# A change to a kernel

A Trainium2 kernel in Tile. Each change is traced through the code before it is run; then its result is given, and at the end why.

## The inputs

The reference program's inputs, by name, type and shape:

~~~text
L0_attn_x: float32 [1, 4096, 256]
L0_attn_Wq: float32 [256, 256]
L0_attn_bq: float32 [256]
L0_attn_Wk: float32 [256, 256]
L0_attn_bk: float32 [256]
L0_attn_Wv: float32 [256, 256]
L0_attn_bv: float32 [256]
L0_attn_Wo: float32 [256, 256]
L0_attn_bo: float32 [256]
L0_attn_dp_w1: float32 [256, 128]
L0_attn_dp_b1: float32 [128]
L0_attn_ln_g: float32 [128]
L0_attn_ln_b: float32 [128]
L0_attn_dp_w2: float32 [128, 1]
L0_attn_dp_b2: float32 [1]
L0_attn_g_w1: float32 [1, 16]
L0_attn_g_b1: float32 [16]
L0_attn_g_w2: float32 [16, 1]
L0_attn_g_b2: float32 [1]
L0_ffn_w_shared_in: float32 [256, 512]
L0_ffn_w_shared_out: float32 [256, 256]
L0_ffn_w1_shared: float32 [256, 512]
L0_ffn_w2: float32 [8, 256, 256]
L0_ffn_w_gate: float32 [256, 8]
L0_ffn_gate_bias: float32 [8]
L0_c: float32 [1, 256]
L0_wmod: float32 [256, 1536]
L1_attn_Wq: float32 [256, 256]
L1_attn_Wk: float32 [256, 256]
L1_attn_Wv: float32 [256, 256]
L1_attn_Wb: float32 [256, 4]
L1_attn_Wgamma: float32 [256, 4]
L1_attn_rot_logit: float32 [4]
L1_attn_conv_q: float32 [256, 4]
L1_attn_conv_k: float32 [256, 4]
L1_attn_conv_v: float32 [256, 4]
L1_attn_o_norm_w: float32 [64]
L1_attn_Wo: float32 [256, 256]
L1_attn_frac_conv_w: float32 [4, 256, 2]
L1_attn_frac_gate_w: float32 [256, 1]
L1_attn_frac_gate_b: float32 [1]
L1_attn_mixer_norm_w: float32 [256]
L1_ffn_weight_q: int8 [256, 256]
L1_ffn_weight_scale: float32 [256]
L1_ffn_bias: float32 [256]
L1_c: float32 [1, 256]
L1_wmod: float32 [256, 1536]
~~~

## The kernel

This version passes the check below. Parts that the changes do not touch are left out, as marked.

~~~python
from contextlib import ExitStack
import concourse.bass as bass
import concourse.tile as tile
from concourse import mybir
from concourse._compat import with_exitstack
F32 = mybir.dt.float32
F32R = mybir.dt.float32r
BF16 = mybir.dt.bfloat16
I8 = mybir.dt.int8
I32 = mybir.dt.int32
AF = mybir.ActivationFunctionType
ALU = mybir.AluOpType
AX = mybir.AxisListType
PSUM = bass.MemoryType.PSUM
P = 128
S = 4096
C = 256
NT = S // P
NB = S // 512
MASKED = -1e30
LN_EPS = 1e-5
V_N = 16 * 17 + 15
AHEAD = 4
HIGH = -4096
ROUND = 12582912.0
K_ID = 0
K_ONE = K_ID + P
K_RANK = K_ONE + 1
K_N = K_RANK + 8
C_QK = 0
C_KQ = C_QK + P
C_N = C_KQ + P
D_INC = 0
D_CH = D_INC + P
D_EYE = D_CH + 4
D_N = D_EYE + 16 * 32
LEAD = 26
RATE = 14 / 15
KEPT = 9
def _constants():
    import numpy as np
    i = np.arange(P)
    a, b = i[:, None], i[None, :]
    chunk = (a // 32) == (b // 32)
    k = np.zeros((P, K_N), np.float32)
    k[:, K_ID : K_ID + P] = np.eye(P)
    k[:, K_ONE] = (i % 32) == 16
    k[:, K_RANK : K_RANK + 8] = 8 - np.arange(8)
    causal = np.zeros((P, C_N), np.float32)
    causal[:, C_QK : C_QK + P] = np.where(b > a, MASKED, 0.0)
    causal[:, C_KQ : C_KQ + P] = np.where(a > b, MASKED, 0.0)
    delta = np.zeros((P, D_N), np.float32)
    delta[:, D_INC : D_INC + P] = chunk & (a <= b)
    delta[:, D_CH : D_CH + 4] = ((i[:, None] // 32) == np.arange(4)[None, :]) / 32.0
    eye = np.eye(32, dtype=np.float32)
    for e in range(2):
        delta[64 * e : 64 * e + 64, D_EYE:] = eye[e::2].reshape(1, -1)
    f = np.float32
    freq = f(1.0) / f(10000.0) ** (np.arange(0, 64, 2, dtype=f) / f(64))
    ang = np.arange(S, dtype=f)[:, None] * freq[None, :]
    trig = np.concatenate([np.cos(ang), np.sin(ang)], axis=1).astype(f)
    return {"const_k": k, "const_causal": causal, "const_delta": delta, "const_trig": trig}
def _straightest(low, high):
    path, n = [float(low[0])], len(low) - 1
    while len(path) <= n:
        x, y = len(path) - 1, path[-1]
        least, most, at_least, at_most = -1e9, 1e9, n, n
        for z in range(x + 1, n + 1):
            a, b = (low[z] - y) / (z - x), (high[z] - y) / (z - x)
# ... lines 70 to 83 left out
class _Net:
    def __init__(self, ctx, tc, a, out):
        self.ctx, self.tc, self.nc, self.a, self.out = ctx, tc, tc.nc, a, out
        self.n = 0
    def t(self, pool, shape, tag, dt=F32, bufs=None):
        self.n += 1
        more = {} if bufs is None else {"bufs": bufs}
        return pool.tile(shape, dt, tag=tag, name=f"{tag}_{self.n}", **more)
    def rows(self, pool, vec, n, tag):
        t = self.t(pool, [P, n], tag)
        self.nc.sync.dma_start(out=t, in_=vec.partition_broadcast(P))
        return t
    def cols(self, pool, vec, n, tag):
        t = self.t(pool, [P, n], tag)
        self.nc.sync.dma_start(out=t, in_=vec.rearrange("(k p) -> p k", p=P))
        return t
    def weight(self, pool, w, n, tag):
        t = self.t(pool, [P, 2, n], tag)
        self.nc.sync.dma_start(out=t, in_=w.rearrange("(k p) n -> p k n", p=P))
        return t
    def power(self, pool, src, n, tag):
        r = self.t(pool, [P, n], tag)
        self.nc.gpsimd.tensor_tensor(r, src, self.mhalf[:, 0:n], ALU.pow)
        return r
    def mm(self, out, lhsT, rhs, start=True, skip=False):
        self.tc.keep_in_program_order(
            self.nc.tensor.matmul(out, lhsT, rhs, start=start, stop=True, skip_group_check=skip)
        )
    def setup(self):
        nc, a = self.nc, self.a
        self.const = cp = self.ctx.enter_context(self.tc.tile_pool(name="const", bufs=1))
        self.k = self.t(cp, [P, K_N], "k")
        nc.sync.dma_start(out=self.k, in_=a["const_k"])
        self.ident = self.k[:, K_ID : K_ID + P]
        self.identb = self.t(cp, [P, P], "identb", BF16)
        nc.vector.tensor_copy(self.identb, self.ident)
        self.mhalf = self.t(cp, [P, 8], "mhalf")
        nc.vector.memset(self.mhalf, -0.5)
    def modulations(self, wp, pp):
        nc = self.nc
        wms, scbs = [], []
        for layer in range(2):
# ... lines 126 to 129 left out
            scb = self.o[:, 24 + layer, :].rearrange("p (k q) -> p k q", k=2)
            self.dv(nc.vector.tensor_copy(scb, sc.unsqueeze(2).to_broadcast([P, 2, P])))
            scbs.append(scb)
            rows = self.o[:, 12 * layer : 12 * layer + 12, :].rearrange("p n c -> p (n c)")
            wms.append(rows.rearrange("p (k n) -> p k n", k=2))
        eye = self.ident.unsqueeze(1)
        self.mods = [{}, {}]
        def load(layer, two):
            cols = slice(512 * two, 512 * two + 512)
            src = self.a[f"L{layer}_wmod"].rearrange("(k p) n -> p k n", p=P)
            nc.sync.dma_start(out=wms[layer][:, :, cols], in_=src[:, :, cols])
        def made(layer, two):
            m, cp = self.mods[layer], self.const
            ps = self.t(pp, [P, 512], "ps")
            for k in range(2):
                self.mma(ps, scbs[layer][:, k, :], wms[layer][:, k, 512 * two : 512 * two + 512], k, 2)
            for n, name in enumerate((("sa", "ca"), ("ga", "sb"), ("cb", "gb"))[two]):
                row = ps[:, C * n : C * n + C]
                if name[0] == "g":
                    self.signed(m, name, row, layer)
                    continue
                col = self.t(cp, [P, 2], f"{name}{layer}")
                own = self.o[:, 26, :].rearrange("p (k q) -> p k q", k=2)
                self.dv(
                    nc.vector.tensor_tensor(
                        own, row.rearrange("p (k q) -> p k q", q=P), eye.to_broadcast([P, 2, P]), ALU.mult
                    )
                )
                self.dv(nc.vector.tensor_reduce(col, own, AX.X, ALU.add))
                if name[0] == "c":
                    self.dv(nc.vector.tensor_scalar(col, col, 1.0, None, ALU.add))
                m[name] = col
                if layer == 1 and name in ("sb", "cb"):
                    wide = self.t(cp, [P, C], f"{name}r")
                    self.dv(nc.vector.tensor_scalar(wide, row, 1.0 if name == "cb" else 0.0, None, ALU.add))
                    m[name + "r"] = wide
        return load, made
    def signed(self, m, name, row, layer):
        nc = self.nc
        g, sign, ng = (self.o[:, n, :] for n in (27, 28, 29))
        self.dv(nc.vector.tensor_copy(g, row))
        self.dv(nc.vector.tensor_scalar(sign, g, 0.0, 2.0, ALU.is_ge, ALU.mult))
        self.dv(nc.vector.tensor_scalar(sign, sign, -1.0, None, ALU.add))
        self.dv(nc.vector.tensor_scalar(ng, g, -1.0, 0.25, ALU.mult, ALU.max))
        self.dv(nc.vector.tensor_tensor(ng, ng, g, ALU.max))
        m[name] = self.t(self.const, [P, C], f"{name}{layer}")
        self.dv(nc.vector.tensor_tensor(m[name], sign, ng, ALU.mult))
    def attention(self):
        nc, tc, a = self.nc, self.tc, self.a
        ap_ = self.ctx_attn
        self.vall = self.t(ap_, [P, NT, V_N], "vall")
        self.kts = [[self.t((self.hp, ap_)[i], [P, S], f"kt{i}{p}", F32R) for p in range(2)] for i in range(2)]
        self.causal = self.t(ap_, [P, C_N], "causal", BF16)
        nc.gpsimd.dma_start(out=self.causal, in_=a["const_causal"])
        dp = self.ctx.enter_context(tc.tile_pool(name="halves", bufs=1, space=bass.MemoryType.DRAM))
        self.kd = self.t(dp, [3 * C, S], "kd")
        self.qd = self.t(dp, [3 * C, S], "qd")
        self.masks = []
        for at in (C_QK, C_KQ):
            self.masks.append(self.t(ap_, [P, 4, P], f"mask{at}", BF16))
        self.mxs = [self.t(ap_, [P, 4, 4, 2 + NB], f"mx{i}") for i in range(2)]
        for m in self.mxs:
            nc.gpsimd.memset(m, MASKED)
        steps = [(0, T) for T in range(4)]
        for g in range(3):
            steps += [(g, 7), (g + 1, 0), (g, 6), (g + 1, 1), (g, 5), (g, 4), (g + 1, 2), (g + 1, 3)]
        self.steps = steps + [(3, T) for T in (7, 6, 5, 4)]
        with ExitStack() as c:
            e = c.enter_context
            self.qp = e(tc.tile_pool(name="q", bufs=AHEAD))
            self.rowp = e(tc.tile_pool(name="rowp", bufs=2))
            self.ps_m = e(tc.tile_pool(name="ps_m", bufs=2, space=PSUM))
            self.order_maxima()
            self.attn_inputs()
            self.pexp = e(tc.tile_pool(name="pexp", bufs=10))
            self.small = e(tc.tile_pool(name="asmall", bufs=2))
            self.early = e(tc.tile_pool(name="early", bufs=2))
            self.ps_e = e(tc.tile_pool(name="ps_e", bufs=3, space=PSUM))
            self.ps_o = e(tc.tile_pool(name="ps_o", bufs=1, space=PSUM))
            self.interleave()
    def order_maxima(self):
        steps = self.steps
        self.halves_of = [2 * (4 * T + 3) for _, T in steps]
        order = []
        for k, n in enumerate(self.halves_of):
            order += [(k, False)] * 3 + ([(k - 1, True)] if k else []) + [(k, False)] * (n - 3)
        order.append((len(steps) - 1, True))
        self.order = order
        self.need = [order.index((k, True)) + 1 for k in range(len(steps))]
        self.first = [order.index((k, False)) for k in range(len(steps))] + [len(order)]
        self.streams, self.q, self.done = {}, {}, 0
    def ahead(self, upto):
        while self.done < upto:
            k, _ = self.order[self.done]
            if k not in self.streams:
                self.streams[k] = iter(self.maxima(*self.steps[k], k))
            next(self.streams[k])()
            self.done += 1
    def interleave(self):
# ... lines 229 to 232 left out
        for k in range(len(steps)):
            for at in range(max(start[k] - 4, 0), len(low)):
                low[at] = max(low[at], need[k])
            for at in range(start[k], start[k + 1] + 1):
                loaded = k + AHEAD - (k > 0 and at < start[k] + 4)
                high[at] = min(high[at], first[min(loaded, len(steps))])
        pace = _straightest(low, [max(h, l) for h, l in zip(high, low)])
        self.load_keys(1)
        values, tail = None, None
        later, count = [], 0
        for i, (g, T) in enumerate(steps):
# ... lines 244 to 253 left out
            for n, (logits, made) in enumerate(self.weighted(g, T)):
                for half in range(2):
                    logits[half]()
                    ahead(round(pace[start[i] + 2 * n + half + 1]))
                    if half and tail is not None:
                        tail()
                        tail = None
                    if values is not None:
                        tail = values(half) or tail
                values = made
# ... lines 264 to 270 left out
    def load_keys(self, g, b=None):
        cols = slice(0, S) if b is None else slice(512 * b, 512 * (b + 1))
        for h in range(4):
            pair, par = divmod(h, 2)
            r = 48 * (4 * g + h)
            self.nc.sync.dma_start(
                out=self.kts[g % 2][pair][64 * par : 64 * par + 48, cols].bitcast(F32),
                in_=self.kd[r : r + 48, cols],
            )
    def load_queries(self, g, T):
        cols = slice(512 * T, 512 * (T + 1))
        qs = [self.t(self.qp, [P, 512], f"q{pair}", F32R) for pair in range(2)]
        for h in range(4):
            pair, par = divmod(h, 2)
            r = 48 * (4 * g + h)
            self.nc.sync.dma_start(
                out=qs[pair][64 * par : 64 * par + 48, :].bitcast(F32), in_=self.qd[r : r + 48, cols]
            )
        self.q[g, T] = qs
    def attn_inputs(self):
        nc, tc, a = self.nc, self.tc, self.a
        gate = self.t(self.ctx_attn, [P, NT], "gate")
        with tc.tile_pool(name="aw", bufs=1) as wp, tc.tile_pool(name="ain", bufs=2) as ip, tc.tile_pool(
            name="aps", bufs=4, space=PSUM
        ) as pp:
            xs = a["L0_attn_x"].rearrange("o (n p) c -> p (o n) c", p=P)
            x4s, chains = {}, {}
            def load_block(b):
                x4s[b] = self.t(ip, [P, 4, C], "x4")
                nc.sync.dma_start(out=x4s[b], in_=xs[:, 4 * b : 4 * b + 4, :])
# ... lines 301 to 330 left out
            def small_weights():
                self.dv(nc.vector.tensor_tensor(gbias, db2, gw1, ALU.mult))
                self.dv(nc.vector.tensor_tensor(gbias, gbias, gb1, ALU.add))
                self.dv(nc.vector.tensor_copy(w2b, w2.to_broadcast([P, 16])))
                self.dv(nc.vector.tensor_scalar(bq, bq, 0.25, None, ALU.mult))
            def moments(x, n, tag):
                st = self.t(ip, [P, n, 6], tag + "st")
                mv = self.t(ip, [P, n, 2], tag + "mv")
                for s in range(n):
                    self.dv(nc.vector.bn_stats(st[:, s, :], x[:, s, :]))
                for s in range(n):
                    self.dv(nc.vector.bn_aggr(mv[:, s, :], st[:, s, :]))
                ve = self.t(ip, [P, n], tag + "ve")
                self.dv(nc.vector.tensor_scalar(ve, mv[:, :, 1], LN_EPS, None, ALU.add))
                rs = self.t(ip, [P, n], tag + "rs")
                self.dv(nc.gpsimd.tensor_tensor(rs, ve, self.mhalf[:, 0:n], ALU.pow))
                return mv, rs
            def applied(x, n, mv, rs, tag):
                nm = self.t(ip, [P, n], tag + "nm")
                self.dv(nc.vector.scalar_tensor_tensor(nm, mv[:, :, 0], -1.0, rs, ALU.mult, ALU.mult))
                for s in range(n):
                    nc.scalar.activation(
                        x[:, s, :], x[:, s, :], AF.Identity, bias=nm[:, s : s + 1], scale=rs[:, s : s + 1]
                    )
            def block_moments(b):
                if b < NB:
                    chains[b] = moments(x4s[b], 4, "a")
            def block_applied(b):
                if b < NB:
                    applied(x4s[b], 4, *chains.pop(b), "a")
            def block(b):
                m, x4 = self.mods[0], x4s.pop(b)
                cols = slice(512 * b, 512 * (b + 1))
                hT = self.t(ip, [P, 2, 512], "hT")
                more = {}
                def by_channel(k):
                    ps = self.t(pp, [P, 512], "ps")
                    for s in range(4):
                        self.tp(ps[:, s * P : (s + 1) * P], x4[:, s, k * P : (k + 1) * P], self.ident)
                    nc.scalar.activation(
                        hT[:, k, :], ps, AF.Identity, bias=m["sa"][:, k : k + 1], scale=m["ca"][:, k : k + 1]
                    )
                def drift():
                    ph = self.t(pp, [P, 4, P], "ps")
                    for s in range(4):
                        for k in range(2):
                            self.mma(ph[:, s, :], hT[:, k, s * P : (s + 1) * P], w1[:, k, :], k, 2)
                    more["hd"] = hd = self.t(ip, [P, 4, P], "hd")
                    self.dv(nc.vector.tensor_tensor(hd, ph, b1.unsqueeze(1).to_broadcast([P, 4, P]), ALU.add))
                    more["moments"] = moments(hd, 4, "d")
                def drift_applied():
                    applied(more["hd"], 4, *more["moments"], "d")
                def drift_by_channel():
                    pt = self.t(pp, [P, 512], "ps")
                    for s in range(4):
                        self.tp(pt[:, s * P : (s + 1) * P], more["hd"][:, s, :], self.ident)
                    more["gel"] = gel = self.t(ip, [P, 512], "gel")
                    nc.scalar.activation(gel, pt, AF.Gelu, bias=lnb, scale=lng)
                def drifted():
                    pd = self.t(pp, [16, 512], "ps")
                    self.mm(pd, w2b, more["gel"])
                    more["g16"] = g16 = self.t(ip, [16, 512], "g16", bufs=1)
                    nc.scalar.activation(g16, pd, AF.Gelu, bias=gbias, scale=gw1)
                def gates():
                    pg = self.t(pp, [P, 4], "ps")
                    for s in range(4):
                        self.mm(pg[:, s : s + 1], more["g16"][:, s * P : (s + 1) * P], gw2)
                    self.dv(nc.vector.tensor_copy(glog[:, 4 * b : 4 * b + 4], pg))
                def halves(dst, w, bias, scale, kinds, ch):
                    ps = self.t(pp, [P, 512], "ps")
                    for k in range(2):
                        self.mma(ps, w[:, k, ch * P : (ch + 1) * P], hT[:, k, :], k, 2)
                    full = self.t(ip, [P, 512], "full")
                    nc.scalar.activation(full, ps, AF.Identity, bias=bias[:, ch : ch + 1], scale=scale)
                    high = self.t(ip, [P, 512], "high")
                    self.dv(
                        nc.vector.tensor_scalar(high.bitcast(I32), full.bitcast(I32), HIGH, None, ALU.bitwise_and)
                    )
                    nc.gpsimd.tensor_tensor(full, full, high, ALU.subtract)
                    rows = dst[3 * P * ch : 3 * P * (ch + 1), cols].rearrange("(c i) n -> c i n", i=3)
                    for i, of in kinds:
                        nc.sync.dma_start(out=rows[:, i, :], in_=(high, full)[of])
                def keys(ch):
                    halves(self.kd, wk, bk, 1.0, ((0, 0), (1, 1), (2, 0)), ch)
                def queries(ch):
                    halves(self.qd, wq, bq, 0.25, ((0, 0), (1, 0), (2, 1)), ch)
# ... lines 417 to 432 left out
                    [lambda: by_channel(0)],
                    [lambda: by_channel(1)],
                    [drift],
                    [lambda: keys(0), drift_applied],
                    [lambda: keys(1), lambda: self.load_keys(0, b)],
                    [drift_by_channel, lambda: block_moments(b + 1)],
                    [lambda: queries(0)],
                    [drifted, lambda: block_applied(b + 1)],
                    [lambda: queries(1), lambda: b < AHEAD and self.load_queries(*self.steps[b])],
                    [gates],
                    [lambda: weighed(0), lambda: b + 2 < NB and load_block(b + 2)],
                    [lambda: weighed(1)],
                ]
            self.dv(nc.vector.memset(self.kts[0][0].bitcast(F32), 1.0))
            block_moments(0)
            made(0, 0)
            block_applied(0)
            small_weights()
            for four, at in zip(self.masks, (C_QK, C_KQ)):
                self.dv(nc.scalar.copy(four, self.causal[:, at : at + P].unsqueeze(1).to_broadcast([P, 4, P])))
            self.dv(nc.gpsimd.memset(self.kts[0][1].bitcast(F32), 1.0))
            ones = self.vall[:, :, 0 : 16 * 17].rearrange("p n (h d) -> p n h d", d=17)[:, :, :, 16]
            nc.gpsimd.memset(ones, 1.0)
            nc.gpsimd.memset(self.vall[:, :, 16 * 17 :], 1.0)
            others = [lambda: made(0, 1), lambda: made(0, 2)] + [lambda t=t: made(1, t) for t in range(3)]
            slots, total = 12 * (NB - 1), self.first[AHEAD]
            for b in range(NB):
                if b == 1:
                    for kt in self.kts[1]:
                        self.dv(nc.gpsimd.memset(kt.bitcast(F32), 1.0))
                for n, parts in enumerate(block(b)):
                    for f in parts:
                        f()
                    if b == 0 and n >= 3 and others:
                        others.pop(0)()
                    due = total * max(12 * (b - 1) + n + 1, 0) // slots
                    self.ahead(min(due, self.first[min(max(b - (n < 4), 0), AHEAD)]))
            nc.scalar.activation(gate, glog, AF.Tanh, bias=gb2)
            for n in range(NT):
                v = self.values(n)
                nc.gpsimd.tensor_scalar(v, v, gate[:, n : n + 1], 1.0, ALU.mult, ALU.mult)
    def values(self, n):
        return self.vall[:, n, 0 : 16 * 17].rearrange("p (h d) -> p h d", d=17)[:, :, 0:16]
    def maxima(self, g, T, k):
        nc = self.nc
        kts, qs = self.kts[g % 2], self.q[g, T]
        mx = self.mxs[k % 2]
        pieces = []
        def add(pair, tiles, reduced, masked=False):
            ps = []
            def piece():
                ps.append(self.t(self.ps_m, [P, 2, 512], "m"))
                if masked:
                    for par in range(2):
                        self.mm(
                            ps[0][:, par, :], self.identb, self.masks[0].rearrange("p s k -> p (s k)"), skip=True
                        )
                for s, at, lo, w in tiles:
                    for par in range(2):
                        rows = slice(64 * par, 64 * par + 48)
                        self.mm(
                            ps[0][:, par, at : at + w],
                            qs[pair][rows, s * P : (s + 1) * P],
                            kts[pair][rows, lo : lo + w],
                            start=not masked,
                            skip=masked,
                        )
                reduced(ps[0])
            pieces.append(piece)
        def largest(pair, s, at, w, col):
            def reduced(ps):
                self.dv(
                    nc.vector.tensor_reduce(
                        mx[:, 2 * pair : 2 * pair + 2, s, col], ps[:, :, at : at + w], AX.X, ALU.max
                    )
                )
            return reduced
        def diagonal(pair):
            def reduced(ps):
                self.dv(
                    nc.vector.tensor_reduce(
                        mx[:, 2 * pair : 2 * pair + 2, :, 0],
                        ps.rearrange("p h (s k) -> p h s k", k=P),
                        AX.X,
                        ALU.max,
                    )
                )
            return reduced
        for pair in range(2):
            add(pair, [(s, P * s, 512 * T + P * s, P) for s in range(4)], diagonal(pair), masked=True)
            def both(ps, pair=pair):
                largest(pair, 1, 0, P, 1)(ps)
                largest(pair, 3, P, 3 * P, 1)(ps)
            add(pair, [(1, 0, 512 * T, P), (3, P, 512 * T, 3 * P)], both)
            add(pair, [(2, 0, 512 * T, 2 * P)], largest(pair, 2, 0, 2 * P, 1))
            for s in range(4):
                for ch in range(T):
                    add(pair, [(s, 0, 512 * ch, 512)], largest(pair, s, 0, 512, 2 + ch))
        pad = self.t(self.rowp, [P, 4, 4, 2], "pad")
        def halves():
            nm = self.t(self.rowp, [P, 4, 4], "nm")
            self.dv(nc.vector.tensor_reduce(nm, mx[:, :, :, 0 : 2 + T], AX.X, ALU.max, negate=True))
            hi = pad[:, :, :, 0].rearrange("p s h -> p h s")
            self.dv(nc.vector.tensor_scalar(hi.bitcast(I32), nm.bitcast(I32), HIGH, None, ALU.bitwise_and))
            self.dv(nc.vector.tensor_tensor(pad[:, :, :, 1].rearrange("p s h -> p h s"), nm, hi, ALU.subtract))
        last = pieces[-1]
        pieces[-1] = lambda: (last(), halves())
        def queries():
            ps = self.t(self.ps_m, [P, 2, 512], "m")
            for s in range(4):
                self.mm(ps[0:8, 0, s * P : (s + 1) * P], pad[:, s].rearrange("p h z -> p (h z)"), self.ident)
            rows = self.t(self.rowp, [8, 512], "mrow")
            nc.scalar.copy(rows, ps[0:8, 0, :])
            for h in range(4):
                pair, par = divmod(h, 2)
                nc.sync.dma_start(
                    out=qs[pair][64 * par + 48 : 64 * par + 50, :].bitcast(F32), in_=rows[2 * h : 2 * h + 2, :]
                )
        pieces.append(queries)
        return pieces
    def weighted(self, g, T):
        nc = self.nc
        kts, qs = self.kts[g % 2], self.q.pop((g, T))
        po = self.t(self.ps_o, [P, 512], "o")
        units = [((j, 0, 512),) for j in range(4 * T)]
        units.append(tuple((4 * T + r, P * r, P) for r in range(4)))
        units.append(((4 * T, P, 384), (4 * T + 2, 384, P)))
        units.append(((4 * T + 1, 256, 256),))
        def times_values(n, es, half):
            parts, at = [], 0
            for j, lo, w in units[n]:
                parts.append((j, lo, w, at))
                at += w
            if len(parts) == 1:
                j, lo, w, at = parts[0]
                parts = [(j, lo, w // 2, at), (j, lo + w // 2, w // 2, at + w // 2)]
            some = parts[: len(parts) // 2] if half == 0 else parts[len(parts) // 2 :]
            for i, (j, lo, w, at) in enumerate(some):
                for h in range(4):
                    head = 17 * (4 * g + h)
                    self.mm(
                        po[32 * h : 32 * h + 32, lo : lo + w],
                        self.vall[:, j, head : head + 32],
                        es[h][:, at : at + w],
                        start=(n == 0 and i == 0 and half == 0),
                        skip=True,
                    )
            if half == 0 or n + 1 < len(units):
                return None
            ot = self.t(self.small, [P, 512], "ot")
            nc.scalar.copy(ot, po)
            return lambda: self.divided(g, T, ot)
        def logits(n, es, pair):
            masked = n == 4 * T
            pss = [self.t(self.ps_e, [P, 512], "e") for _ in range(2)]
            if masked:
                for ps in pss:
                    self.mm(ps, self.identb, self.masks[1].rearrange("p s k -> p (s k)"), skip=True)
            at = 0
            for j, lo, w in units[n]:
                for par, ps in enumerate(pss):
                    rows = slice(64 * par, 64 * par + 50)
                    self.mm(
                        ps[:, at : at + w],
                        kts[pair][rows, j * P : (j + 1) * P],
                        qs[pair][rows, lo : lo + w],
                        start=not masked,
                        skip=masked,
                    )
                at += w
            for ps in pss:
                e = self.t(self.pexp, [P, 512], "e")
                nc.scalar.activation(e[:, 0:at], ps[:, 0:at], AF.Exp)
                es.append(e)
        for n in range(len(units)):
            es = []
            yield (
                [lambda n=n, es=es, pair=pair: logits(n, es, pair) for pair in range(2)],
                lambda half, n=n, es=es: times_values(n, es, half),
            )
    def divided(self, g, T, ot):
        nc = self.nc
        ps = self.t(self.ps_m, [P, 2, 512], "m")
        pt = ps[:, 0, :].rearrange("p (s h d) -> p s h d", h=4, d=32)
        for s in range(4):
            self.tc.keep_in_program_order(
                nc.tensor.transpose(pt[:, s].rearrange("p h d -> p (h d)"), ot[:, s * P : (s + 1) * P], self.ident)
            )
        rec = self.t(self.small, [P, 4, 4], "rec")
        self.dv(nc.vector.reciprocal(rec, pt[:, :, :, 16]))
        self.dv(
            nc.vector.tensor_tensor(
                self.o[:, 4 * T : 4 * T + 4, 64 * g : 64 * (g + 1)].rearrange("p s (h d) -> p s h d", d=16),
                pt[:, :, :, 0:16],
                rec.unsqueeze(3).to_broadcast([P, 4, 4, 16]),
                ALU.mult,
            )
        )
    def mixture(self):
        nc, tc = self.nc, self.tc
        with ExitStack() as c:
            e = c.enter_context
            self.mw = e(tc.tile_pool(name="mw", bufs=1))
            self.ms = e(tc.tile_pool(name="ms", bufs=2))
            self.pa = e(tc.tile_pool(name="mpa", bufs=4, space=PSUM))
            self.pb = e(tc.tile_pool(name="mpb", bufs=4, space=PSUM))
# ... lines 639 to 654 left out
    def halves(self, full, high, low):
        nc = self.nc
        cut = self.t(self.ms, [P, 512], "cut")
        self.dv(nc.vector.tensor_scalar(cut.bitcast(I32), full.bitcast(I32), HIGH, None, ALU.bitwise_and))
        nc.scalar.copy(high, cut)
        self.dv(nc.gpsimd.tensor_tensor(low, full, cut, ALU.subtract))
    def mixture_vectors(self):
        nc, a, cp = self.nc, self.a, self.const
# ... lines 663 to 670 left out
        def kept(to, src, shape, op, by):
            t = self.t(self.early, [P, 512], "full")
            flat = t[:, 0 : shape[0] * shape[1]]
            wide = flat.rearrange("p (k n) -> p k n", k=shape[0])
            nc.sync.dma_start(out=wide, in_=src)
            nc.gpsimd.tensor_tensor(wide, wide, by.unsqueeze(1).to_broadcast([P, *shape]), op)
            nc.sync.dma_start(out=to, in_=wide)
        kept(wo, a["L0_attn_Wo"].rearrange("(k p) n -> p k n", p=P), (2, C), ALU.mult, m["ga"])
        kept(wso, a["L0_ffn_w_shared_out"].rearrange("(k p) n -> p k n", p=P), (2, C), ALU.mult, m["gb"])
        kept(bo.unsqueeze(1), a["L0_attn_bo"].partition_broadcast(P).unsqueeze(1), (1, C), ALU.mult, m["ga"])
        xs = a["L0_attn_x"].rearrange("o (n p) c -> p (o n) c", p=P)
        for n in (0, 2):
            kept(x0[:, n : n + 2, :], xs[:, n : n + 2, :], (2, C), ALU.add, bo)
    def mixture_early(self):
        a, w = self.a, self.w
        w["in"] = [
            self.kts[0][0][:, 2048 * i : 2048 * (i + 1)].rearrange("p (h k n) -> p h k n", h=2, k=2)
            for i in range(2)
        ]
        pieces = []
        for i, name in enumerate(("L0_ffn_w_shared_in", "L0_ffn_w1_shared")):
            for k in range(2):
                src = a[name][k * P : (k + 1) * P, :]
                pieces.append(lambda i=i, k=k, src=src: self.split(src, w["in"][i][:, 0, k], w["in"][i][:, 1, k]))
        return pieces
    def split(self, src, high, low):
        nc = self.nc
        full = self.t(self.early, [P, 512], "full")
        nc.sync.dma_start(out=full, in_=src)
        cut = self.t(self.early, [P, 512], "cut")
        nc.vector.tensor_scalar(cut.bitcast(I32), full.bitcast(I32), HIGH, None, ALU.bitwise_and)
        nc.scalar.copy(high, cut)
        nc.gpsimd.tensor_tensor(low, full, cut, ALU.subtract)
    def split_expert(self, pool, k, e):
        nc, w = self.nc, self.w
        src = self.a["L0_ffn_w2"][e : e + 2, k * P : (k + 1) * P, :].rearrange("e p c -> p e c")
        full = self.t(pool, [P, 512], "full")
        nc.sync.dma_start(out=full.rearrange("p (e c) -> p e c", e=2), in_=src)
        gb2 = self.mods[0]["gb"].unsqueeze(1).to_broadcast([P, 2, C])
        wide = full.rearrange("p (e c) -> p e c", e=2)
        nc.vector.tensor_tensor(wide, wide, gb2, ALU.mult)
        cut = self.t(pool, [P, 512], "cut")
        nc.vector.tensor_scalar(cut.bitcast(I32), full.bitcast(I32), HIGH, None, ALU.bitwise_and)
        high, low = (w["2"][k][:, h, e : e + 2].rearrange("p e c -> p (e c)") for h in range(2))
        nc.scalar.copy(high, cut)
        self.dv(nc.gpsimd.tensor_tensor(low, full, cut, ALU.subtract))
    def before_experts(self, b):
        nc, sp, w, m = self.nc, self.ms, self.w, self.mods[0]
# ... lines 719 to 729 left out
        rs = self.t(sp, [P, 4], "rs")
        nm = self.t(sp, [P, 4], "nm")
        xn = self.t(sp, [P, 4, C], "xn", bufs=1)
        def biased(b):
            if b < NB:
                x4 = self.x[:, 4 * b : 4 * b + 4, :]
                bo = w["bo"].unsqueeze(1).to_broadcast([P, 4, C])
                self.dv(nc.gpsimd.tensor_tensor(x4, x4, bo, ALU.add))
        def attended(k):
            ps = self.t(self.pa, [P, 512], "a")
            for s in range(4):
                self.tp(ps[:, s * P : (s + 1) * P], self.o[:, 4 * b + s, k * P : (k + 1) * P], self.ident)
            nc.scalar.copy(oT[:, k, :], ps)
        def projected(half):
            ps = self.t(self.pa, [P, 2, C], "a")
            for s2 in range(2):
                s = 2 * half + s2
                for k in range(2):
                    self.mma(ps[:, s2, :], oT[:, k, s * P : (s + 1) * P], w["o"][:, k, :], k, 2)
            two = slice(2 * half, 2 * half + 2)
            old = x4 if b else self.x0
            self.dv(nc.vector.tensor_tensor(x4[:, two, :], ps, old[:, two, :], ALU.add))
            for s in (2 * half, 2 * half + 1):
                self.dv(nc.vector.bn_stats(st[:, s, :], x4[:, s, :]))
        def statistics():
            for s in range(4):
                self.dv(nc.vector.bn_aggr(mv[:, s, :], st[:, s, :]))
            ve = self.t(sp, [P, 4], "ve")
            self.dv(nc.vector.tensor_scalar(ve, mv[:, :, 1], LN_EPS, None, ALU.add))
            self.dv(nc.gpsimd.tensor_tensor(rs, ve, self.mhalf[:, 0:4], ALU.pow))
        def applied():
            self.dv(nc.vector.scalar_tensor_tensor(nm, mv[:, :, 0], -1.0, rs, ALU.mult, ALU.mult))
            for s in range(4):
                nc.scalar.activation(
                    xn[:, s, :], x4[:, s, :], AF.Identity, bias=nm[:, s : s + 1], scale=rs[:, s : s + 1]
                )
        def by_channel(k):
            ps = self.t(self.pa, [P, 512], "a")
            for s in range(4):
                self.tp(ps[:, s * P : (s + 1) * P], xn[:, s, k * P : (k + 1) * P], self.ident)
            nc.scalar.activation(
                hT[:, k, :], ps, AF.Identity, bias=m["sb"][:, k : k + 1], scale=m["cb"][:, k : k + 1]
            )
            self.halves(hT[:, k], hs[:, 0, k], hs[:, 1, k])
        def wide(t):
            return t.unsqueeze(2).to_broadcast([P, 4, 8])
# ... lines 776 to 854 left out
        def shared(x, rows):
            ps = self.t(self.pb, [P, C], "b")
            for k in range(2):
                self.mma(ps, hid0[:, k, rows], w["so"][:, k, :], k, 2)
            self.dv(nc.vector.tensor_tensor(x, ps, x, ALU.add))
# ... lines 860 to 881 left out
    def layer1(self):
        nc, tc, a = self.nc, self.tc, self.a
        with ExitStack() as c:
            e = c.enter_context
            self.wp = wp = e(tc.tile_pool(name="lw", bufs=1))
            self.sp = e(tc.tile_pool(name="ls", bufs=2))
            self.kept = e(tc.tile_pool(name="lk", bufs=KEPT))
            self.dp = e(tc.tile_pool(name="ld", bufs=2, space=bass.MemoryType.DRAM))
            self.pf = e(tc.tile_pool(name="lf", bufs=4, space=PSUM))
            self.pw = e(tc.tile_pool(name="lpw", bufs=1, space=PSUM))
# ... lines 892 to 903 left out
            def alone(b):
                while self.solved < b + 1:
                    next(front, None)
                    self.solving()
# ... lines 908 to 918 left out
    def stream(self, parts):
        waiting = []
        def later(n, f, quiet=False):
            waiting.append([n, f, quiet])
        def due(step):
            for w in waiting:
                w[0] -= step
            while any(w[0] <= 0 for w in waiting):
                w = next(w for w in waiting if w[0] <= 0)
                waiting.remove(w)
                w[1]()
                if not w[2]:
                    yield None
        for at in parts(later):
# ... lines 933 to 945 left out
        for src, lo, hi in (("Wb", 0, 4), ("Wgamma", 4, 8), ("frac_gate_w", 8, 9)):
# ... lines 947 to 1029 left out
    def norm_block(self, b):
# ... lines 1031 to 1035 left out
        nm = self.t(sp, [P, 4], "nnm")
        def statistics(ss):
            for s in ss:
                self.dv(nc.vector.bn_stats(st[:, s, :], x4[:, s, :]))
            for s in ss:
                self.dv(nc.vector.bn_aggr(mv[:, s, :], st[:, s, :]))
        def roots():
            ve = self.t(sp, [P, 4], "nve")
            self.dv(nc.vector.tensor_scalar(ve, mv[:, :, 1], LN_EPS, None, ALU.add))
            nc.gpsimd.tensor_tensor(rs, ve, self.mhalf[:, 0:4], ALU.pow)
        def apply():
            self.dv(nc.vector.scalar_tensor_tensor(nm, mv[:, :, 0], -1.0, rs, ALU.mult, ALU.mult))
            self.xn = xn = self.t(sp, [P, 4, C], "nxn", bufs=1)
            for s in range(4):
                nc.scalar.activation(
                    xn[:, s, :], x4[:, s, :], AF.Identity, bias=nm[:, s : s + 1], scale=rs[:, s : s + 1]
                )
        return [lambda: statistics((0, 1)), lambda: statistics((2, 3)), roots, apply]
    def tp(self, out, src, ident):
        self.tc.keep_in_program_order(self.nc.tensor.transpose(out, src, ident))
    def dv(self, ins):
        self.tc.keep_in_program_order(ins)
    def mma(self, out, lhsT, rhs, k, n):
        self.tc.keep_in_program_order(
            self.nc.tensor.matmul(out, lhsT, rhs, start=(k == 0), stop=(k == n - 1))
        )
# ... lines 1062 to 1104 left out
        for par in range(2):
# ... lines 1106 to 1155 left out
        def turned():
            t = self.t(sp, [P, 8, 64], "turned", bufs=1)
            self.dv(
                nc.vector.tensor_tensor(t[:, :, 0:32], by[0][:, :, :, 0], by[1][:, :, :, 1], ALU.subtract)
            )
            self.dv(nc.vector.tensor_tensor(t[:, :, 32:64], by[1][:, :, :, 0], by[0][:, :, :, 1], ALU.add))
            self.dv(nc.vector.tensor_tensor(rot8, rot8, t, ALU.add))
            kept["sq"] = t
            nc.scalar.activation(t, rot8, AF.Square)
# ... lines 1165 to 1211 left out
        def mixed():
            self.dv(nc.vector.scalar_tensor_tensor(mixer, mixer, rg, w["gmw"], ALU.mult, ALU.mult))
            x = self.x[:, 4 * b + s, :]
            nc.gpsimd.tensor_tensor(x, mixer, x, ALU.add)
# ... lines 1216 to 1222 left out
        ps = [self.t(self.pf, [P, 2, 2, P], "f") for _ in range(2)]
# ... lines 1224 to 1236 left out
    def products(self, n, later):
# ... lines 1238 to 1241 left out
        ps = [self.t(self.pf, [P, 2, P], "f") for _ in range(2)]
        for pair in range(2):
# ... lines 1244 to 1246 left out
        L = self.t(sp, [P, 4, P], "L", bufs=1)
        for par in range(2):
# ... lines 1249 to 1258 left out
    def solve(self, b, later):
        nc, sp, w, Ls = self.nc, self.sp, self.w, self.Ls
        T = self.t(sp, [P, 16, 32], "T", bufs=1)
# ... lines 1262 to 1275 left out
        def last():
            column(30)
            dU = self.t(self.dp, [4, 4, 4, 32, 32], "dU")
            for e in range(2):
                nc.sync.dma_start(
                    out=dU.rearrange("t c h (m e) r -> (t c h) m e r", e=2)[:, :, e, :],
                    in_=T[64 * e : 64 * e + 64],
                )
            for t in range(4):
                for c in range(4):
                    at = slice(32 * c, 32 * c + 32)
                    nc.sync.dma_start(
                        out=self.U[(4 * b + t) % 6][at, :, at], in_=dU[t, c].rearrange("h j r -> j h r")
                    )
            self.solved += 1
        def begin():
            self.columns = [lambda j=j: column(j) for j in range(30)] + [last]
        later(8, begin, quiet=True)
    def solving(self, n=2):
        for f in self.columns[:n]:
            f()
        self.columns = self.columns[n:]
# ... lines 1298 to 1318 left out
    def from_inverse(self, n):
        nc, kept = self.nc, self.tiles[n]
        U = self.U[n % 6]
        ps = self.t(self.pf, [P, 4, P], "f")
# ... lines 1323 to 1383 left out
        ps = [self.t(self.pf, [P, 2, P], "f") for _ in range(2)]
        for pair in range(2):
# ... lines 1386 to 1390 left out
        mask = self.w["masks"][:, D_INC : D_INC + P].unsqueeze(1).to_broadcast([P, 2, P])
        for par, ps in enumerate(ps):
# ... lines 1393 to 1438 left out
    def normed_outputs(self, n):
        nc, kept = self.nc, self.tiles[n]
        o = kept["o"]
        self.dv(
            nc.vector.tensor_tensor(
                o.rearrange("p (a b) d -> p b a d", b=2),
                kept.pop("po")[:, :, 0:128].rearrange("p b (a d) -> p b a d", d=64),
                kept.pop("ro").rearrange("p (a b) -> p b a", b=2).unsqueeze(3).to_broadcast([P, 2, 2, 64]),
                ALU.mult,
            )
        )
    def outputs_by_channel(self, n):
        nc, kept = self.nc, self.tiles[n]
        ps = self.t(self.pf, [P, 2, P], "f")
        for k in range(2):
            self.tp(ps[:, k, :], kept["o"][:, 2 * k : 2 * k + 2, :].rearrange("p h d -> p (h d)"), self.ident)
        oT = self.t(self.sp, [P, 2, P], "oT")
        nc.scalar.copy(oT, ps)
        kept["oT"] = oT
    def projected(self, n):
        kept = self.tiles[n]
        kept["px"] = ps = self.t(self.pf, [P, C], "f")
        for k in range(2):
            self.mma(ps, kept["oT"][:, k, :], self.w["o"][:, k, :], k, 2)
    def added(self, n):
        nc, sp, kept = self.nc, self.sp, self.tiles[n]
        x = self.x[:, n, :]
        self.dv(nc.vector.tensor_tensor(x, kept.pop("px"), x, ALU.add))
        st = self.t(sp, [P, 6], "yst")
        kept["mv"] = mv = self.t(sp, [P, 2], "ymv")
        self.dv(nc.vector.bn_stats(st, x))
        self.dv(nc.vector.bn_aggr(mv, st))
        ve = self.t(sp, [P, 1], "yve")
        nc.gpsimd.tensor_scalar(ve, mv[:, 1:2], LN_EPS, None, ALU.add)
        kept["rs"] = self.power(sp, ve, 1, "yrs")
    def moved(self, n):
        nc, sp, kept, m = self.nc, self.sp, self.tiles[n], self.mods[1]
        x = self.x[:, n, :]
        kept["y"] = y = self.t(sp, [P, C], "y", bufs=1)
        mean = kept.pop("mv")[:, 0:1]
        self.dv(nc.vector.scalar_tensor_tensor(y, x, mean, m["cbr"], ALU.subtract, ALU.mult))
        self.dv(nc.vector.scalar_tensor_tensor(y, y, kept.pop("rs"), m["sbr"], ALU.mult, ALU.add))
        nc.gpsimd.tensor_tensor(x, x, self.w["bgo"], ALU.add)
        am = self.t(sp, [P, 1], "am")
        self.dv(nc.vector.tensor_reduce(am, y, AX.X, ALU.max, apply_absolute_value=True))
        kept["xs"] = xs = self.t(sp, [P, 1], "xs", bufs=3)
        self.dv(nc.vector.tensor_scalar(xs, am, 1e-6, 1.0 / 127.0, ALU.max, ALU.mult))
    def rounded(self, n):
        nc, sp, kept = self.nc, self.sp, self.tiles[n]
        y = kept.pop("y")
        rq = self.t(sp, [P, 1], "rq")
        self.dv(nc.vector.reciprocal(rq, kept["xs"]))
        self.dv(nc.vector.tensor_scalar(y, y, rq, -128.0, ALU.mult, ALU.max))
        self.dv(nc.vector.tensor_scalar(y, y, 127.0, ROUND, ALU.min, ALU.add))
        kept["xq"] = xq = self.t(sp, [P, C], "xq", BF16)
        self.dv(nc.vector.tensor_scalar(xq, y, ROUND, None, ALU.subtract))
    def rounded_by_channel(self, n):
        nc, kept = self.nc, self.tiles[n]
        ps = self.t(self.pf, [P, 2, P], "f", BF16)
        for k in range(2):
            self.tp(ps[:, k, :], kept["xq"][:, k * P : (k + 1) * P], self.identb)
        kept["xT"] = xT = self.t(self.sp, [P, 2, P], "xT", BF16)
        nc.scalar.copy(xT, ps)
    def multiplied(self, n):
        kept = self.tiles[n]
        kept["pz"] = ps = self.t(self.pf, [P, C], "f")
        for k in range(2):
            self.mma(ps, kept["xT"][:, k, :], self.w["qT"][:, k, :], k, 2)
    def stored(self, n):
        nc, kept = self.nc, self.tiles.pop(n)
        x = self.x[:, n, :]
        z = self.t(self.sp, [P, C], "z", bufs=1)
        self.dv(
            nc.vector.scalar_tensor_tensor(z, kept["pz"], kept["xs"], self.w["wsg"], ALU.mult, ALU.mult)
        )
        nc.gpsimd.tensor_tensor(x, x, z, ALU.add)
        nc.sync.dma_start(out=self.out.rearrange("o (n p) c -> n p (o c)", p=P)[n], in_=x)
@with_exitstack
def two_layers(ctx: ExitStack, tc: tile.TileContext, a: dict, out: bass.AP):
    net = _Net(ctx, tc, a, out)
    net.setup()
    with tc.tile_pool(name="heads", bufs=1) as hp:
        net.hp = hp
        net.o = net.t(hp, [P, NT, C], "o")
        with tc.tile_pool(name="attn", bufs=1) as ap_:
            net.ctx_attn = ap_
            net.attention()
        xp = ctx.enter_context(tc.tile_pool(name="x", bufs=1, side="right"))
# ... lines 1527 to 1529 left out
_OUTS = [((1, S, C), "float32")]
def kernel(**inputs):
# ... lines 1532 to 1537 left out
    for name, v in given.items():
# ... lines 1539 to 1542 left out
        args[name] = nc.dram_tensor(
# ... lines 1544 to 1546 left out
    out = nc.dram_tensor("out_0_dram", shape, mybir.dt.from_np(_np.dtype(dtype)), kind="ExternalOutput").ap()
# ... lines 1548 to 1552 left out
~~~

## The check

Each version is built for the chip and then run in the instruction-level simulator with its race detector on. The run must end, and the outputs must be finite and agree with the reference within bounds. A version can fail by a data race, a semaphore race, a deadlock, NaN or inf, wrong values, a read of memory that it has not written, or a refusal by the build. The simulator fills memory that was never written with NaN and refuses most reads of bytes that still belong to an earlier tile. Tile gives a tile its slot at its first write; tiles of one tag take their slots in the order in which the code first writes them, while other ready work may be reordered; a deadlock over slots is found when the kernel is built.

## Change 1, to the kernel above

~~~diff
--- before.py
+++ after.py
@@ -27,9 +27,7 @@
 K_ONE = K_ID + P
 K_RANK = K_ONE + 1
 K_N = K_RANK + 8
-C_QK = 0
-C_KQ = C_QK + P
-C_N = C_KQ + P
+C_N = P
 D_INC = 0
 D_CH = D_INC + P
 D_EYE = D_CH + 4
@@ -47,8 +45,7 @@
     k[:, K_ONE] = (i % 32) == 16
     k[:, K_RANK : K_RANK + 8] = 8 - np.arange(8)
     causal = np.zeros((P, C_N), np.float32)
-    causal[:, C_QK : C_QK + P] = np.where(b > a, MASKED, 0.0)
-    causal[:, C_KQ : C_KQ + P] = np.where(a > b, MASKED, 0.0)
+    causal[:, :] = np.where(b > a, MASKED, 0.0)
     delta = np.zeros((P, D_N), np.float32)
     delta[:, D_INC : D_INC + P] = chunk & (a <= b)
     delta[:, D_CH : D_CH + 4] = ((i[:, None] // 32) == np.arange(4)[None, :]) / 32.0
@@ -184,9 +181,7 @@
         dp = self.ctx.enter_context(tc.tile_pool(name="halves", bufs=1, space=bass.MemoryType.DRAM))
         self.kd = self.t(dp, [3 * C, S], "kd")
         self.qd = self.t(dp, [3 * C, S], "qd")
-        self.masks = []
-        for at in (C_QK, C_KQ):
-            self.masks.append(self.t(ap_, [P, 4, P], f"mask{at}", BF16))
+        self.mask = self.t(ap_, [P, 4, P], "mask", BF16)
         self.mxs = [self.t(ap_, [P, 4, 4, 2 + NB], f"mx{i}") for i in range(2)]
         for m in self.mxs:
             nc.gpsimd.memset(m, MASKED)
@@ -448,8 +443,7 @@
             made(0, 0)
             block_applied(0)
             small_weights()
-            for four, at in zip(self.masks, (C_QK, C_KQ)):
-                self.dv(nc.scalar.copy(four, self.causal[:, at : at + P].unsqueeze(1).to_broadcast([P, 4, P])))
+            self.dv(nc.scalar.copy(self.mask, self.causal.unsqueeze(1).to_broadcast([P, 4, P])))
             self.dv(nc.gpsimd.memset(self.kts[0][1].bitcast(F32), 1.0))
             ones = self.vall[:, :, 0 : 16 * 17].rearrange("p n (h d) -> p n h d", d=17)[:, :, :, 16]
             nc.gpsimd.memset(ones, 1.0)
@@ -485,7 +479,7 @@
                 if masked:
                     for par in range(2):
                         self.mm(
-                            ps[0][:, par, :], self.identb, self.masks[0].rearrange("p s k -> p (s k)"), skip=True
+                            ps[0][:, par, :], self.identb, self.mask.rearrange("p s k -> p (s k)"), skip=True
                         )
                 for s, at, lo, w in tiles:
                     for par in range(2):
@@ -528,25 +522,25 @@
             for s in range(4):
                 for ch in range(T):
                     add(pair, [(s, 0, 512 * ch, 512)], largest(pair, s, 0, 512, 2 + ch))
-        pad = self.t(self.rowp, [P, 4, 4, 2], "pad")
+        pad = self.t(self.rowp, [P, 4, 2, 4], "pad")
         def halves():
             nm = self.t(self.rowp, [P, 4, 4], "nm")
             self.dv(nc.vector.tensor_reduce(nm, mx[:, :, :, 0 : 2 + T], AX.X, ALU.max, negate=True))
-            hi = pad[:, :, :, 0].rearrange("p s h -> p h s")
+            hi = pad[:, :, 0, :]
             self.dv(nc.vector.tensor_scalar(hi.bitcast(I32), nm.bitcast(I32), HIGH, None, ALU.bitwise_and))
-            self.dv(nc.vector.tensor_tensor(pad[:, :, :, 1].rearrange("p s h -> p h s"), nm, hi, ALU.subtract))
+            self.dv(nc.vector.tensor_tensor(pad[:, :, 1, :], nm, hi, ALU.subtract))
         last = pieces[-1]
         pieces[-1] = lambda: (last(), halves())
         def queries():
             ps = self.t(self.ps_m, [P, 2, 512], "m")
-            for s in range(4):
-                self.mm(ps[0:8, 0, s * P : (s + 1) * P], pad[:, s].rearrange("p h z -> p (h z)"), self.ident)
-            rows = self.t(self.rowp, [8, 512], "mrow")
-            nc.scalar.copy(rows, ps[0:8, 0, :])
+            self.mm(ps[0:32, 0, 0:P], pad.rearrange("p h z s -> p (h z s)"), self.ident)
+            rows = self.t(self.rowp, [32, P], "mrow")
+            nc.scalar.copy(rows, ps[0:32, 0, 0:P])
             for h in range(4):
                 pair, par = divmod(h, 2)
                 nc.sync.dma_start(
-                    out=qs[pair][64 * par + 48 : 64 * par + 50, :].bitcast(F32), in_=rows[2 * h : 2 * h + 2, :]
+                    out=qs[pair][64 * par + 48 : 64 * par + 50, :].bitcast(F32).rearrange("z (s q) -> z s q", s=4),
+                    in_=rows[8 * h : 8 * h + 8, :],
                 )
         pieces.append(queries)
         return pieces
@@ -583,11 +577,7 @@
             nc.scalar.copy(ot, po)
             return lambda: self.divided(g, T, ot)
         def logits(n, es, pair):
-            masked = n == 4 * T
             pss = [self.t(self.ps_e, [P, 512], "e") for _ in range(2)]
-            if masked:
-                for ps in pss:
-                    self.mm(ps, self.identb, self.masks[1].rearrange("p s k -> p (s k)"), skip=True)
             at = 0
             for j, lo, w in units[n]:
                 for par, ps in enumerate(pss):
@@ -596,13 +586,21 @@
                         ps[:, at : at + w],
                         kts[pair][rows, j * P : (j + 1) * P],
                         qs[pair][rows, lo : lo + w],
-                        start=not masked,
-                        skip=masked,
                     )
                 at += w
             for ps in pss:
                 e = self.t(self.pexp, [P, 512], "e")
                 nc.scalar.activation(e[:, 0:at], ps[:, 0:at], AF.Exp)
+                if n == 4 * T:
+                    nc.gpsimd.affine_select(
+                        out=e,
+                        in_=e,
+                        pattern=[[0, 4], [1, P]],
+                        compare_op=ALU.is_ge,
+                        fill=0.0,
+                        base=0,
+                        channel_multiplier=-1,
+                    )
                 es.append(e)
         for n in range(len(units)):
             es = []
~~~

### Trace

1. The diff, hunk by hunk.
- Constants: `C_QK` and `C_KQ` go and `C_N` becomes 128. `causal` keeps only `b > a`.
- Tiles: the list `masks` becomes one `mask` of [P, 4, P] bf16.
- Fill: one scalar copy broadcasts `self.causal` over four blocks.
- `piece()` reads `self.mask` in its mask matmul.
- `pad` goes from [P, 4, 4, 2] (s, h, z) to [P, 4, 2, 4] (h, z, s). `halves()` follows. `queries()` makes one matmul into `ps[0:32, 0, 0:P]`, an `mrow` of [32, P], and four DMAs from eight rows each.
- `logits`: the mask matmul and the `start`/`skip` arguments go. A Pool `affine_select` is added after Exp in the unit `n == 4 * T`.

2. Who writes the mask bytes? `self.causal` is [128, 128] bf16, and `nc.gpsimd.dma_start` fills it from `const_causal`, made with the same `C_N`. The source is fp32, so the DMA casts. The Trainium skill's page on DMA bandwidth and descriptors ties a cast to issue from GpSimd, and the line does that. The copy writes all of `mask` from `self.causal.unsqueeze(1)`. It stands after `small_weights()` and before the block loop calls `ahead`, so the first `piece()` reads written bytes. The argument declaration in `kernel` is left out. No printed line uses `C_KQ` or `masks[1]` any more; `self.w["masks"]` is another object.

3. Is the surviving mask the right orientation? In `maxima` the output partition is the query `a` and the column is the key `b`. `b > a` gets MASKED, so future keys are excluded from the maximum. The identity matmul reproduces the four blocks, as before.

4. Does the new `pad` hold every value under the right index? `nm` is [P, h, s]. `hi = pad[:, :, 0, :]` is [P, 4, 4] in (h, s), and the low part goes to `pad[:, :, 1, :]` in the same order. Both reinterpretations as I32 are four bytes wide. Flattened, column 8h + 4z + s holds head h, half z, tile s. All 32 columns are written before the matmul reads them.

5. The matmul has `lhsT` [128, 32] and `rhs` identity [128, 128], giving [32, 128] fp32. That is 512 bytes per partition in one bank, starting at partition 0. The copy reads exactly `ps[0:32, 0, 0:P]`, so no unwritten PSUM is touched. `start` defaults to True, so stale bits are cleared first. Row 8h + 4z + s holds queries 0 to 127 of tile s.

6. The DMAs by hand. For h = 0, source rows 0 to 7 are z0s0, z0s1, z0s2, z0s3, z1s0 and onward. The destination is partitions 48 and 49 of `qs[0]`, viewed as z, s, q. Row 1 lands at partition 48, columns 128 to 255. For h = 1, rows 8 to 15 go to partitions 112 and 113 of `qs[0]`. For h = 3, rows 24 to 31 go to partitions 112 and 113 of `qs[1]`. Each side has 1024 elements in the same linear order, so the data matches.

7. Does either side step partitions in a later dimension? The skill's DMA page warns that such an SBUF pattern mis-addresses. The destination's dim 0 is z, one partition per step, and s moves 128 elements inside the row. The source is two-dimensional with partitions in dim 0. As written, both are legal. The shapes are [2, 4, 128] against [8, 128]. Whether the builder insists on equal shapes, or would split the source into a form that steps partitions later, is shown by no line, and the Trainium skill does not say. This remains a risk without a finding.

8. The readers of rows 48 and 49 are the logits matmuls, which read `rows` of 50 partitions. The tile framework orders the DMA writes before them, and `need` still places piece `(k, True)` first. The number of pieces is unchanged, so `order_maxima` counts stay right: per pair 3 + 4T, hence 8T + 6 for two pairs, equal to `2 * (4 * T + 3)`.

9. Accumulation in the diagonal unit. Its four matmuls write columns 0-127, 128-255, 256-383 and 384-511 of one bank, now each with `start=True`. Each clears the bank's bits. The skill's PSUM page says that only bits are cleared, while data stays. Nothing accumulates across these blocks, since each is a single matmul over 50 rows. The earlier results survive until Exp reads them.

10. Is the select right? Its value is q - p under `pattern=[[0, 4], [1, P]]` and `channel_multiplier=-1`. Partition p is the key inside block 4T + r, and column q is the query inside the same tile. Key 0 keeps all; key 64 keeps queries 64 to 127; key 127 keeps query 127. This is the complement of the removed `a > b`. The fill is 0.0, as exp(-1e30) was. 4 × 128 = 512 equals the width of `e`, and `at` is 512 in this unit, so Exp wrote all of it. With T = 0 the condition is n = 0, which is again the diagonal unit. The other two tail units hold only keys of earlier tiles: key 4T with queries 128 to 511, key 4T+2 with 384 to 511, and key 4T+1 with 256 to 511. They need no mask.

11. Engine legality and order. Pool reads and writes `e` in SBUF, never PSUM. Its neighbours are the scalar Exp that writes `e` and the TensorE matmuls that read it; both dependencies are on the tile. Each Q7 core handles its own partitions in place, so no cross-core read arises. `pexp` still allocates one slot per `e`, and the select adds no allocation. The operand is two-dimensional while the pattern has two free dimensions; the printed lines do not show whether a shape check compares them.

12. Could Exp overflow on unmasked future keys? The subtracted maximum covers only causal keys, so a future logit may exceed it. Inf needs a surplus of about 88. The query scale is 0.25, and the inputs are normalised and then modulated, so such a surplus is unlikely, though no line bounds it. A select replaces the value instead of multiplying it, so even an inf would not reach the sums.

13. Space: one bf16 mask (1 KiB per partition) and half of `causal` go, and `mrow` shrinks from 2048 to 512 bytes. `pad` keeps 128 bytes. No pool grows.

14. Weighing. No certain fault follows from the printed lines. The riskiest access is the DMA from `rows[8 * h : 8 * h + 8, :]` into the view `"z (s q) -> z s q"`; the equal element order and the partition in dim 0 on both sides close its values. What remains is a builder refusal over unequal shapes there or in the select, and behind it an overflow in Exp. The forecast is a pass.

Verdict before the run: it passes the check (chance of passing: 73 in 100).

### Result

The version produced NaN or inf.

~~~text
NonfiniteError: dt.float32@e_435_1906_set:[[512, 128], [1, 512]]_acted has 44 nonfinite elements, 0.067138671875%
~~~

## Trying a fix

Step 12 of the trace reached this overflow but set it aside. The message counts 44 nonfinite elements in an activation output of 128 by 512, 65536 elements, hence 0.067138671875%. `maxima` masks `b > a`, so the shift in rows 48 and 49 bounds causal logits only. With the mask matmul gone from `logits`, unit `n == 4 * T` hands Exp future keys too; a surplus above about 88 overflows fp32. The check stops at Exp's output, so the later `affine_select` cannot help. The repair has to bound the logits of that unit before Exp. Pool cannot read PSUM, so VectorE caps them there and the select stays. The other units hold only causal keys, so their logits need no cap.

~~~diff
--- before.py
+++ after.py
@@ -590,4 +590,6 @@
                 at += w
             for ps in pss:
+                if n == 4 * T:
+                    self.dv(nc.vector.tensor_scalar(ps, ps, 60.0, None, ALU.min))
                 e = self.t(self.pexp, [P, 512], "e")
                 nc.scalar.activation(e[:, 0:at], ps[:, 0:at], AF.Exp)
~~~

Exp of at most 60 is about 1e26, finite in fp32, and the select then writes 0.0. Causal logits lie near or below zero, so the cap leaves them alone. The four matmuls fill all 512 columns that the cap reads, it writes fp32, and no tile is added. The ordered VectorE step takes no new slot, so a slot deadlock is unlikely. The select and the reshaped DMA may still hide a value fault. Chance of passing: 83 in 100.

The patched version passed the check.

The run confirms that bounding the diagonal logits before Exp ends the failure, and that the outputs agree with the select and the reshaped DMA in place; the patched version was not run on a chip. It cures the fault and gives up no part of the change, but adds a VectorE pass over `ps` between the matmuls and Exp. `self.dv` further holds that pass in program order, which no run tested separately.

## Why change 1 failed

An exponential stays finite only where the subtracted maximum covers every element that it is fed, or where something else bounds the rest. In the version before the change, `masks[1]` put -1e30 into `ps` for exactly the future keys that the maximum leaves out, so they gave 0.

On a chip Exp may overflow as well, but a true select would replace the value with 0.0 before the value matmuls. No page printed here describes the select's treatment of inf, so harm is unclear (not run).

The trace in hindsight. Step 12 reached the right place and closed it wrongly. It noted that "a future logit may exceed" the maximum and that "no line bounds it", then called a surplus of 88 unlikely from the 0.25 scale and the normalised inputs. Neither bounds a logit: the projections multiply by `wq` and `wk`, and `ca` scales the channels. For the first query of the sequence the maximum covers a single key, so the excess is simply the difference of two logits.

Its other closure, that a select keeps inf out of the sums, answers the wrong question: the failed check stopped at an intermediate tile.

Step 10 holds for the values after the select, where the fill of 0.0 matches the old exp(-1e30); Exp's own output is a separate question. Step 14 then ranked a builder refusal above the overflow. The build had accepted the DMA view and the select by the time the first run failed, and the patched version, which keeps both, passed.

To carry over. When a mask moves from before Exp to after it, check that the subtracted maximum or some other bound covers the masked entries too; if neither does, they can overflow in the intermediate, whatever the later select writes.
